# A change to a kernel

A Trainium2 kernel in Tile. Each change is traced through the code before it is run; then its result is given, and at the end why.

## The inputs

From the reference program:

~~~python
kernel_name = 'mk_conv_attn_hybrid_d4_conv_nhwc128_9c205d'
~~~

The reference program's inputs, by name, type and shape:

~~~text
x: float32 [8, 56, 56, 128]
L0_conv_w_in: float32 [128, 128]
L0_conv_b_in: float32 [128]
L0_conv_dw_w: float32 [128, 1, 3, 3]
L0_conv_dw_b: float32 [128]
L0_conv_bn_g: float32 [128]
L0_conv_bn_b: float32 [128]
L0_conv_bn_m: float32 [128]
L0_conv_bn_v: float32 [128]
L0_conv_w_off: float32 [128, 72]
L0_conv_b_off: float32 [72]
L0_conv_w_msk: float32 [128, 36]
L0_conv_b_msk: float32 [36]
L0_conv_w_out: float32 [128, 128]
L0_conv_b_out: float32 [128]
L0_conv_ln1_g: float32 [128]
L0_conv_ln1_b: float32 [128]
L0_conv_w_fc1: float32 [128, 512]
L0_conv_b_fc1: float32 [512]
L0_conv_w_fc2: float32 [512, 128]
L0_conv_b_fc2: float32 [128]
L0_conv_ln2_g: float32 [128]
L0_conv_ln2_b: float32 [128]
L0_conv_gamma1: float32 [128]
L0_conv_gamma2: float32 [128]
L2_attn_W_k: float32 [128, 128]
L2_attn_W_q: float32 [128, 128]
L2_attn_W_v: float32 [128, 128]
L2_attn_W_o: float32 [128, 128]
L2_ffn_gate_w: float32 [64, 128]
L2_ffn_gate_b: float32 [64]
L2_ffn_weight1: float32 [64, 129, 512]
L2_ffn_weight2: float32 [64, 513, 128]
L3_attn_w_in: float32 [384, 128]
L3_attn_w_out: float32 [128, 128]
L3_attn_b_out: float32 [128]
L3_attn_ln_w: float32 [128]
L3_ffn_gate_w: float32 [64, 128]
L3_ffn_gate_b: float32 [64]
L3_ffn_weight1: float32 [64, 129, 512]
L3_ffn_weight2: float32 [64, 513, 128]
~~~

## The kernel

This version passes the check below. Parts that the changes do not touch are left out, as marked.

~~~python
from contextlib import ExitStack
import concourse.bass as bass
import concourse.tile as tile
from concourse import mybir
from concourse._compat import with_exitstack
from concourse.masks import make_identity
F32 = mybir.dt.float32
I32 = mybir.dt.int32
AF = mybir.ActivationFunctionType
ALU = mybir.AluOpType
AX = mybir.AxisListType
PSUM = bass.MemoryType.PSUM
DRAM = bass.MemoryType.DRAM
NB, IH, IW, C = 8, 56, 56, 128
S = IH * IW
T = 112
NT = S // T
# ... lines 18 to 20 left out
KT = -(-S // 128)
PW = IW + 2
GRP, NP, CG = 4, 9, 32
GP = GRP * NP
NPOS = (PW - 2) * PW + PW - 1
PT = -(-NPOS // 128)
XPAD = PT * 128 + PW + 2
VW = IW + 4
PH, PX, NX = 7, 4, 14
SW = PX + 4
KP = (PH + 4) * SW
R4 = 4 * C
WB, WCOLS, WSTEP, WITER, WEPS = 64, NB * S * C // 64, 9, 5, 0.01
WHALF = WCOLS // 2
HD, DK = 8, 16
H3, D3 = 4, 32
E, HID, EG = 64, 512, 4
EPS = 1e-5
SMALL = 60.0
BOUND = 40.0
# ... lines 41 to 47 stand in the diff
    nc = tc.nc
    k = Consts()
    k.ident = pool.tile([128, 128], F32, name="ident")
    make_identity(nc, k.ident)
    k.eps = pool.tile([128, 1], F32, name="eps_col")
    nc.vector.memset(k.eps, EPS)
    k.mhalf = pool.tile([128, 32], F32, name="mhalf")
    nc.vector.memset(k.mhalf, -0.5)
    k.ones = pool.tile([1, 128], F32, name="ones_row")
    nc.vector.memset(k.ones, 1.0)
    k.ones_c = pool.tile([128, 1], F32, name="ones_col")
    nc.vector.memset(k.ones_c, 1.0)
    k.rows4 = pool.tile([EG, EG, 32], F32, name="rows4")
    nc.vector.tensor_copy(k.rows4, k.ident[:EG, :EG].unsqueeze(2).to_broadcast([EG, EG, 32]))
    k.rows4 = k.rows4.rearrange("p a b -> p (a b)")
    return k
def row_bc(nc, pool, ap, parts, name):
    t = pool.tile([parts, ap.shape[-1]], F32, name=name)
    nc.sync.dma_start(t, ap.partition_broadcast(parts))
    return t
def col(nc, pool, ap, name):
    n = ap.shape[0] // 128
    t = pool.tile([128, n], F32, name=name)
    with nc.allow_non_contiguous_dma(reason="a small vector over the partitions"):
# ... lines 72 to 87 left out
def transpose_group(nc, k, ps, tag, dst, src, copy):
    p = ps.tile([128, GT, T], F32, tag=tag, name="p_tr")
    for i in range(GT):
        nc.tensor.transpose(p[:, i, :], src[:, i, :], k.ident[:T, :T])
    copy(dst, p.rearrange("p a b -> p (a b)"))
def conv_layer(tc, k, x, w, z):
    nc = tc.nc
    n_batch = x.shape[0]
    with ExitStack() as ctx:
        cp = ctx.enter_context(tc.tile_pool(name="l0c", bufs=1))
        dp = ctx.enter_context(tc.tile_pool(name="l0d", bufs=1, space=DRAM))
# ... lines 99 to 104 left out
        q.w_in = cp.tile([C, C], F32, name="w_in")
        nc.sync.dma_start(q.w_in, w["w_in"])
        q.b_in = cp.tile([1, C], F32, name="b_in")
        nc.sync.dma_start(q.b_in, w["b_in"].unsqueeze(0))
        q.w_out = cp.tile([C, C], F32, name="w_out")
        nc.sync.dma_start(q.w_out, w["w_out"])
        q.w1 = cp.tile([C, R4], F32, name="w1")
        nc.sync.dma_start(q.w1, w["w_fc1"])
        q.w2 = cp.tile([C, 4, C], F32, name="w2")
        nc.sync.dma_start(q.w2, w["w_fc2"].rearrange("(f p) c -> p f c", p=128))
        q.b1 = col(nc, cp, w["b_fc1"], "b1")
        q.b_out = col(nc, cp, w["b_out"], "b_out")
        q.b2 = col(nc, cp, w["b_fc2"], "b2")
        q.scl, q.sft = [], []
        for i in ("1", "2"):
            gam = row_bc(nc, cp, w["gamma" + i], T, "gam" + i)
            g = row_bc(nc, cp, w[f"ln{i}_g"], T, "lng" + i)
            b = row_bc(nc, cp, w[f"ln{i}_b"], T, "lnb" + i)
# ... lines 123 to 126 left out
        far = cp.tile([T, 2 * n_batch], F32, name="far")
        near = cp.tile([1, 1], I32, name="near")
        with ExitStack() as pre:
            ip = pre.enter_context(tc.tile_pool(name="l0i", bufs=1))
            hp = pre.enter_context(tc.tile_pool(name="l0h", bufs=2))
            ps = pre.enter_context(tc.tile_pool(name="l0p", bufs=8, space=PSUM))
# ... lines 133 to 167 left out
            for i in range(2):
                xp = ip.tile([C, PW, PW], F32, name=f"xp{i}")
                nc.gpsimd.memset(xp, 0.0)
                images.append(xp)
            for n in range(n_batch):
# ... lines 173 to 176 left out
                xp = images[n % 2]
                for g in range(NG):
# ... lines 179 to 185 left out
                    nc.scalar.copy(xp[:, 1 + 8 * g : 9 + 8 * g, 1 : IW + 1], p)
                pj = hp.tile([IH, IW, C], F32, name="pj")
                for u in range(0, IW, GT):
# ... lines 189 to 196 left out
                    for i in range(GT):
                        nc.tensor.matmul(
                            p[:, i],
                            xp[:, 1 : IH + 1, 1 + u + i],
                            q.w_in,
# ... lines 202 to 210 left out
                acc = hp.tile([C, IH, IW], F32, name="acc")
                for j in range(9):
                    view = xp[:, j // 3 : j // 3 + IH, j % 3 : j % 3 + IW]
                    if j == 0:
                        nc.vector.tensor_scalar(acc, view, dw[:, 0:1], None, ALU.mult)
                    else:
                        nc.vector.scalar_tensor_tensor(
                            acc, view, dw[:, j : j + 1], acc, ALU.mult, ALU.add
                        )
                hT = hp.tile([C, PH, PX, T // NX, NX], F32, name="hT")
                a4 = acc.rearrange("p (a r) (b s) -> p r a b s", r=PH, s=PX)
# ... lines 222 to 284 left out
def sample_near(tc, k, q, n_batch):
    nc = tc.nc
    with ExitStack() as ctx:
        bp = ctx.enter_context(tc.tile_pool(name="snb", bufs=1))
        op = ctx.enter_context(tc.tile_pool(name="sno", bufs=1))
        xp = ctx.enter_context(tc.tile_pool(name="snx", bufs=3))
        hp = ctx.enter_context(tc.tile_pool(name="snh", bufs=1))
        rp = ctx.enter_context(tc.tile_pool(name="snr", bufs=2))
        wp = ctx.enter_context(tc.tile_pool(name="snw", bufs=2))
        ps = ctx.enter_context(tc.tile_pool(name="sns", bufs=4, space=PSUM))
        pst = ctx.enter_context(tc.tile_pool(name="snt", bufs=2, space=PSUM))
        psp = ctx.enter_context(tc.tile_pool(name="snp", bufs=2, space=PSUM))
# ... lines 297 to 304 left out
        def weights(n):
            nc.gpsimd.memset(windows[:, :, :, : 5 * GRP], 0.0)
            for r0 in range(0, PH, 2):
                n_r = min(2, PH - r0)
                om = rp.tile([T, 2 * PX, 3 * GP], F32, name="om")[:, : n_r * PX]
                nc.sync.dma_start(om, q.om[n, :, r0 * PX : (r0 + n_r) * PX])
                yield
                mask_softmax(nc, rp, om)
# ... lines 313 to 331 left out
                for p in range(NP):
                    i, j = p // 3, p % 3
                    pr = rp.tile([T, 2 * PX, 3, 3 * GRP], F32, name="pr")[:, : n_r * PX]
# ... lines 335 to 352 left out
        def sample(n):
            px = None
            for m in range(0, T, 16):
                p = psp.tile([C, 16, NT], F32, tag="p", name="p_smp")
                for i in range(16):
                    cy, cx = (m + i) // NX, (m + i) % NX
                    if cx == 0:
                        px = xp.tile([KP, NX, C], F32, name="px")
# ... lines 361 to 366 left out
                    for g in range(GRP):
                        ch = slice(CG * g, CG * g + CG)
# ... lines 369 to 377 left out
        def finish(n, r, xt, zt):
            p = ps.tile([C, QC], F32, tag="m", name="p_y")
            nc.tensor.matmul(
                p,
                q.w_out,
# ... lines 383 to 437 left out
def mlp(tc, k, q, wp, ps, n, r, yT, xt, zt):
# ... lines 439 to 441 left out
    def back(src):
        p = ps.tile([T, GT, C], F32, tag="m", name="p_tok")
        for i in range(GT):
            nc.tensor.transpose(p[:, i], src[:, i * T : (i + 1) * T], k.ident)
# ... lines 446 to 477 left out
def sample_any(tc, k, q, x, n):
    nc = tc.nc
    with ExitStack() as ctx:
        bp = ctx.enter_context(tc.tile_pool(name="sab", bufs=1))
        wp = ctx.enter_context(tc.tile_pool(name="saw", bufs=1))
        ps = ctx.enter_context(tc.tile_pool(name="sap", bufs=6, space=PSUM))
        idx = bp.tile([T, NT, GP], I32, name="idx")
        wt = bp.tile([T, NT, GP, 4], F32, name="wt4")
        with tc.tile_pool(name="sac", bufs=1) as tp:
            corner_table(tc, k, q, x, n, tp, ps)
        with tc.tile_pool(name="saa", bufs=1) as tp:
# ... lines 489 to 493 left out
        for g in range(NG):
# ... lines 495 to 524 left out
            nc.tensor.matmul(p, q.w_out, sT, start=True, stop=True)
# ... lines 526 to 529 left out
def corner_table(tc, k, q, x, n, bp, ps):
# ... lines 531 to 535 left out
    xp = bp.tile([C, XPAD], F32, name="xp")
    nc.vector.memset(xp, 0.0)
    xpi = xp[:, : PW * PW].rearrange("p (y x) -> p y x", x=PW)
# ... lines 539 to 555 left out
    for i in range(PT):
        p = ps.tile([128, 4, C], F32, tag="m", name="p_tab")
        for c in range(4):
            at = i * 128 + (c // 2) * PW + c % 2
            nc.tensor.matmul(
                p[:, c, :], xp[:, at : at + 128], q.w_in, start=True, stop=False
# ... lines 562 to 570 left out
        src = p.rearrange("p c (g d) -> p g c d", g=GRP)
        for g in range(GRP):
            if (i + g) % 2:
                nc.vector.tensor_copy(sb[:, g], src[:, g])
            else:
                nc.scalar.copy(sb[:, g], src[:, g])
# ... lines 577 to 582 left out
def corners(tc, q, n, bp, idx, wt):
# ... lines 584 to 592 left out
    py = bp.tile([T, 1], F32, name="py")
# ... lines 594 to 633 left out
    at_i = bp.tile([T, 2 * NT * GP], I32, name="at_i", tag="tmp")
# ... lines 635 to 638 left out
    over = bp.tile([T, 2 * NT * GP], F32, name="over", tag="tmp")
# ... lines 640 to 643 left out
    rest = bp.tile([T, 2, NT, GP], F32, name="rest", tag="tmp")
# ... lines 645 to 663 left out
def whiten_layer(tc, k, z, y):
# ... lines 665 to 670 left out
    with ExitStack() as ctx:
        bp = ctx.enter_context(tc.tile_pool(name="l1b", bufs=1))
        wp = ctx.enter_context(tc.tile_pool(name="l1w", bufs=3))
        sp = ctx.enter_context(tc.tile_pool(name="l1s", bufs=2))
        ps = ctx.enter_context(tc.tile_pool(name="l1p", bufs=3, space=PSUM))
        ps1 = ctx.enter_context(tc.tile_pool(name="l1p1", bufs=1, space=PSUM))
        ps2 = ctx.enter_context(tc.tile_pool(name="l1p2", bufs=2, space=PSUM))
# ... lines 678 to 688 left out
        for h in range(2):
            rows = slice(h * WB, (h + 1) * WB)
# ... lines 691 to 732 left out
        sq = bp.tile([WB, WB], F32, name="sq")
        nc.vector.tensor_tensor(sq, a, a, ALU.mult)
        ssum = bp.tile([WB, 1], F32, name="ssum")
        nc.vector.tensor_reduce(ssum, sq, AX.X, ALU.add)
# ... lines 737 to 796 left out
def load_tokens(nc, dst, src):
    nc.sync.dma_start(dst, src.rearrange("(t p) c -> p t c", p=T))
def norm_and_transpose(nc, k, pool, ps, tag, x, xn, xT):
    mv, rs = norm_stats(nc, k, pool, x, NT, "nt")
    for t in range(NT):
        normalize(nc, xn[:, t], x[:, t], mv, rs, t)
    for g in range(NG):
        transpose_group(
# ... lines 805 to 809 left out
            xn[:, g * GT : (g + 1) * GT],
# ... lines 811 to 814 left out
def attention_keys(tc, k, w, yv, kT_out, va_out, low, bias, small, sels):
    nc = tc.nc
    n_b = yv.shape[0]
    with ExitStack() as ctx:
        cp = ctx.enter_context(tc.tile_pool(name="akc", bufs=1))
        zero = cp.tile([128, S], F32, name="zero")
# ... lines 821 to 826 left out
        ps = ctx.enter_context(tc.tile_pool(name="akp", bufs=6, space=PSUM))
        vas = []
        for i in range(2):
            va = cp.tile([128, 2, KT, 4, 32], F32, name=f"va{i}")
# ... lines 831 to 834 left out
        tops = cp.tile([128, n_b], F32, name="tops")
        wk = w.wk.rearrange("p h d -> p (h d)")
        for n in range(n_b):
# ... lines 838 to 846 left out
            for g in range(NG):
                xn = bp.tile([T, GT, C], F32, name="xn")
                for i in range(GT):
                    normalize(nc, xn[:, i], t_sb[:, g * GT + i], mv, rs, g * GT + i)
                transpose_group(
                    nc, k, ps, "m", xT[:, g * QC : (g + 1) * QC], xn, nc.scalar.copy
                )
            kT = bp.tile([128, 2, S], F32, name="kT", bufs=1)
            for g in range(2):
                for c in range(NG):
                    cols = slice(c * QC, (c + 1) * QC)
# ... lines 858 to 886 left out
            sq = bp.tile([128, 2 * KT * 4, DK], F32, name="sq", bufs=1)
            v = va.rearrange("p g t j d -> p (g t j) d")[:, :, :DK]
            nc.gpsimd.tensor_tensor(sq, v, v, ALU.mult)
            top = bp.tile([128, 2 * KT * 4], F32, name="top")
            nc.vector.tensor_reduce(top, sq, AX.X, ALU.add)
            nc.vector.tensor_reduce(tops[:, n : n + 1], top, AX.X, ALU.max)
        col = cp.tile([128, 1], F32, name="top_c")
# ... lines 894 to 896 left out
        one = cp.tile([1, 1], F32, name="top_1")
# ... lines 898 to 901 left out
        nc.vector.tensor_scalar(small, low[:1], -SMALL, None, ALU.is_ge)
# ... lines 903 to 971 left out
        nc.vector.tensor_scalar(
            got[:, j], got[:, j], mv[:, j, :1], rs[:, j : j + 1], ALU.subtract, ALU.mult
        )
    nc.vector.tensor_reduce(pool, got.rearrange("p j c -> p c j"), AX.X, ALU.add)
    yield "pe"
    p = ps.tile([C, 2, E], F32, tag="a", name="p_pool")
    nc.tensor.transpose(p.rearrange("c h e -> c (h e)"), pool, k.ident)
    nc.vector.tensor_copy(x_out, p)
class Block:
    def __init__(self, n, g, j, steps):
        self.n, self.g, self.j, self.steps = n, g, j, steps
def attend(tc, k, w, bias, y, kT_in, va_in, t_out, gate, pool_out, sel_out):
    nc = tc.nc
    n_b = y.shape[0]
    gate_w, gate_b = gate
    yf = y.rearrange("n h w c -> n (h w) c")
    with ExitStack() as ctx:
        ctx.enter_context(tc.manual_schedule(engines={mybir.EngineType.PE}))
# ... lines 990 to 997 stand in the diff
        psm = ctx.enter_context(tc.tile_pool(name="atm", bufs=1, space=PSUM))
        first = first_rows(nc, bp)
        wo = bp.tile([128, 2, C], F32, name="wo")
        nc.gpsimd.memset(wo, 0.0)
        for g in range(2):
            for j in range(4):
                a = 64 * g + DK * j
                nc.sync.dma_start(wo[32 * j : 32 * j + DK, g], w.wo[a : a + DK])
        parts = [(n, g) for n in range(n_b) for g in range(2)]
        steps = []
        for n, g in parts:
            for j in range(NJ):
                kinds = [("off", [t]) for t in range(4 * j)]
                kinds += [("own", [t]) for t in range(4 * j, 4 * j + 4)]
                kinds += [("own", [KT - 1])]
                steps.append(Block(n, g, j, kinds))
            kinds = [("own", list(range(t, t + 8))) for t in range(0, KT - 1, 8)]
            steps.append(Block(n, g, NJ, kinds + [("own", [KT - 1])]))
        keys, accs, exps, later, pend = {}, {}, {}, [], []
        def load(n, g, c):
            if c < NJ:
                kT = kp.tile([128, QB], F32, name="kT")
# ... lines 1020 to 1024 left out
            nc.sync.dma_start(kT, kT_in[n, g, :, c * QB : c * QB + m])
            nc.sync.dma_start(
                va.rearrange("p t j d -> p (t j d)"),
                va_in[n, g, :, c * QB : c * QB + tiles * 128],
# ... lines 1029 to 1038 left out
        def scores(b, i):
            kind, ts = b.steps[i]
            q = keys[b.n, b.g, b.j][0]
            width = q.shape[1]
            m = min(128, S - 128 * ts[0])
            ss = [pss.tile([128, 2, QB], F32, tag="s", name="p_s") for _ in range(2)]
            for u, t in enumerate(ts):
                for j in range(4):
                    nc.tensor.matmul(
                        ss[j // 2][:m, j % 2, u * width : (u + 1) * width],
                        key_tile(b.n, b.g, t, j),
                        q[32 * j : 32 * j + 32],
                        start=True,
                        stop=True,
                    )
            es = []
            for s in ss:
                e = ep.tile([128, 2, QB], F32, name="e")
                cols = slice(0, len(ts) * width)
                nc.scalar.activation(e[:m, :, cols], s[:m, :, cols], AF.Exp, bias=bias[:m])
                es.append(e)
            exps[b, i] = es
            if kind == "off":
                turn(b, i, es)
        turned = {}
# ... lines 1064 to 1085 stand in the diff
            width = keys[b.n, b.g, b.j][0].shape[1]
            m = min(128, S - 128 * ts[0])
            for u, t in enumerate(ts):
                for j in range(4):
                    nc.tensor.matmul(
                        av[32 * j : 32 * j + 32, :width],
                        value_tile(b.n, b.g, t, j),
                        es[j // 2][:m, j % 2, u * width : (u + 1) * width],
                        start=(i == 0 and u == 0),
                        stop=(i == len(b.steps) - 1 and u == len(ts) - 1),
                    )
        def transposed_sums(b, i):
            yt = turned.pop((b, i))
            p = psm.tile([128, QB], F32, tag="a", name="p_t")
            for c in range(4):
                for j in range(4):
                    nc.tensor.matmul(
                        p[32 * j : 32 * j + 32, : QB // 2],
                        value_tile(b.n, b.g, 4 * b.j + c, j),
                        yt[:, :, :, j, c].rearrange("p q a f -> p a q f"),
                        start=(c == 0),
                        stop=(c == 3),
                    )
            half = slice(i % 2 * (QB // 2), (i % 2 + 1) * (QB // 2))
            acc = accs[b.n, b.g, i // 2][:, half]
            nc.vector.tensor_tensor(acc, acc, p[:, : QB // 2], ALU.add)
        def finish(n):
            h = n % 2
            if h == 0:
                prs[n // 2] = bp.tile([128, S], F32, name="pr")
            pr = prs[n // 2]
            for c in range(NJ + 1):
                width = min(QB, S - c * QB)
                m = min(128, width)
                nt = width // m
                rows = slice(c * QB, c * QB + width)
                t_sb = wp.tile([128, 4, C], F32, name="t", bufs=2)
                tg = t_sb[:m, :nt]
# ... lines 1124 to 1130 stand in the diff
                    nc.vector.tensor_tensor(
                        x[:, :, :DK],
                        x[:, :, :DK],
                        r.unsqueeze(2).to_broadcast([128, width // 32, DK]),
                        ALU.mult,
                    )
                    nc.vector.transpose(acc, x.rearrange("p b d -> p (b d)"))
                    yield "any"
                yield "pe"
                p = psm.tile([128, 4, C], F32, tag="a", name="p_o")[:m, :nt]
                for i in range(nt):
                    for g in range(2):
                        nc.tensor.matmul(
                            p[:, i],
                            accs[n, g, c][:, i * m : (i + 1) * m],
                            wo[:, g],
                            start=(g == 0),
                            stop=(g == 1),
                        )
                nc.vector.tensor_tensor(tg, tg, p, ALU.add)
                for g in range(2):
                    del accs[n, g, c]
                at = slice(h * S + c * QB, h * S + c * QB + width)
                nc.sync.dma_start(
                    t_out[n // 2][at].rearrange("(i p) c -> p i c", p=m), tg
                )
                st = wp.tile([128, 4, 6], F32, name="st")
                mv = wp.tile([128, 4, 2], F32, name="mv")
                for i in range(nt):
                    nc.vector.bn_stats(st[:m, i], tg[:, i])
                    nc.vector.bn_aggr(mv[:m, i], st[:m, i])
                rs = wp.tile([128, 4], F32, name="rs")[:m, :nt]
                ms = wp.tile([128, 4], F32, name="ms")[:m, :nt]
                nc.vector.tensor_scalar(rs, mv[:m, :nt, 1], EPS, None, ALU.add)
                nc.gpsimd.tensor_tensor(rs, rs, k.mhalf[:m, :nt], ALU.pow)
                nc.vector.scalar_tensor_tensor(
# ... lines 1167 to 1173 stand in the diff
                        tg[:, i],
                        AF.Identity,
                        bias=ms[:, i : i + 1],
                        scale=rs[:, i : i + 1],
                    )
                yield "any"
                yield "pe"
                p = psm.tile([128, QB], F32, tag="a", name="p_xt")[:, :width]
                for i in range(nt):
                    nc.tensor.transpose(
                        p[:, i * m : (i + 1) * m], xn[:, i], k.ident[:m, :m]
                    )
                xT = wp.tile([C, QB], F32, name="xT")[:, :width]
                nc.scalar.copy(xT, p)
                yield "any"
                yield "pe"
                e = slice(E * h, E * h + E)
                p = psm.tile([128, QB], F32, tag="a", name="p_g")[e, :width]
                nc.tensor.matmul(p, gate_w, xT, start=True, stop=True)
                nc.vector.tensor_scalar(pr[e, rows], p, gate_b[e], None, ALU.add)
# ... lines 1194 to 1212 left out
        def ready(at):
            return pend and at - pend[0][0] >= LAG
        line = [(b, i) for b in steps for i in range(len(b.steps))]
        for c in (0, NJ, 1):
# ... lines 1217 to 1219 left out
        for at, (b, i) in enumerate(line):
# ... lines 1221 to 1224 left out
            if in_part == 60 and (b.n, b.g) != parts[-1]:
                nxt = parts[parts.index((b.n, b.g)) + 1]
                for c in (0, NJ, 1):
                    load(*nxt, c)
            in_part += 1
            if at + 1 < len(line):
                scores(*line[at + 1])
            want = later and wants[0] == "pe"
            if ready(at) and not (turn_taken and want):
                transposed_sums(*pend.pop(0)[1])
                turn_taken = True
                go_on(False)
            else:
                turn_taken = False
                go_on(True)
            if i == 0:
                av = psa.tile([128, QB], F32, tag="av", name="av")
            weighted(b, i, av)
            if b.steps[i][0] == "off" and i % 2:
                pend.append((at, (b, i // 2)))
# ... lines 1245 to 1251 stand in the diff
                if b.j == NJ and b.g == 1:
                    ends.append((at + 8, b.n))
            if ends and ends[0][0] <= at and not any(
                x[1][0].n == ends[0][1] for x in pend
            ):
                later.append(finish(ends.pop(0)[1]))
        while pend:
            transposed_sums(*pend.pop(0)[1])
        for _, n in ends:
            later.append(finish(n))
        while later:
            go_on(True)
def attend_any(tc, k, w, yv, kT_in, va_in, t_out, gate_w, gate_b, pool_out, sel_out):
    nc = tc.nc
    n_b = yv.shape[0]
    with tc.For_i(0, n_b) as n:
        with tc.tile_pool(name="tok1", bufs=1) as tp:
            t = tp.tile([T, NT, C], F32, name="t")
            load_tokens(nc, t, yv[n])
            with ExitStack() as ctx:
# ... lines 1272 to 1276 left out
                psm = ctx.enter_context(tc.tile_pool(name="aam", bufs=2, space=PSUM))
                for g in range(NG):
                    tiles = slice(g * GT, (g + 1) * GT)
# ... lines 1280 to 1282 left out
                    for i in range(GT):
                        nc.tensor.matmul(
                            p[:, i], aT[:, i * T : (i + 1) * T], w.wo, start=True, stop=True
# ... lines 1286 to 1288 left out
            route(tc, k, t, gate_w, gate_b, pool_out[n], sel_out[n])
# ... lines 1290 to 1307 left out
def attention_any(tc, k, w, kT_in, va_in, att, g):
    nc = tc.nc
    with ExitStack() as ctx:
        bp = ctx.enter_context(tc.tile_pool(name="anb", bufs=1))
        wp = ctx.enter_context(tc.tile_pool(name="anw", bufs=3))
        pss = ctx.enter_context(tc.tile_pool(name="ans", bufs=2, space=PSUM))
        psa = ctx.enter_context(tc.tile_pool(name="ana", bufs=2, space=PSUM))
        psm = ctx.enter_context(tc.tile_pool(name="anm", bufs=2, space=PSUM))
# ... lines 1316 to 1325 left out
        for t in range(NT):
            for j in range(4):
                rows = slice(32 * j, 32 * j + DK)
# ... lines 1329 to 1359 left out
        for c in range(NG):
            av = psa.tile([128, QC], F32, tag="av", name="av")
            for t, m in key_tiles():
                for jj in range(2):
                    s = pss.tile([128, 2, 512], F32, tag="s", name="p_s")
                    for u in range(2):
                        rows = slice(32 * (2 * jj + u), 32 * (2 * jj + u) + 32)
# ... lines 1367 to 1398 left out
def route(tc, k, t_sb, gate_w, gate_b, pool_out, sel_out):
    nc = tc.nc
    with ExitStack() as ctx:
        bp = ctx.enter_context(tc.tile_pool(name="rtb", bufs=1))
        wp = ctx.enter_context(tc.tile_pool(name="rtw", bufs=2))
        ps = ctx.enter_context(tc.tile_pool(name="rtp", bufs=4, space=PSUM))
        ps1 = ctx.enter_context(tc.tile_pool(name="rtp1", bufs=1, space=PSUM))
        xn = bp.tile([T, NT, C], F32, name="xn")
        xT = bp.tile([C, S], F32, name="xT")
        norm_and_transpose(nc, k, wp, ps, "m", t_sb, xn, xT)
        pr = bp.tile([E, S], F32, name="pr")
        for c in range(NG):
            cols = slice(c * QC, (c + 1) * QC)
            p = ps.tile([E, QC], F32, tag="m", name="p_g")
            nc.tensor.matmul(p, gate_w, xT[:, cols], start=True, stop=True)
            nc.vector.tensor_scalar(pr[:, cols], p, gate_b, None, ALU.add)
# ... lines 1415 to 1417 left out
        acc = ps1.tile([C, E], F32, name="acc")
        for g in range(NG):
# ... lines 1420 to 1427 left out
            for i in range(GT):
                t = g * GT + i
                nc.tensor.matmul(
                    acc, xn[:, t], sT[:, i], start=(t == 0), stop=(t == NT - 1)
                )
        out = wp.tile([C, E], F32, name="pooled")
        nc.vector.tensor_copy(out, acc)
        nc.sync.dma_start(pool_out, out)
def spread(tc, t_sb, sel_in, out_in):
    nc = tc.nc
    with ExitStack() as ctx:
        bp = ctx.enter_context(tc.tile_pool(name="spb", bufs=1))
        ps = ctx.enter_context(tc.tile_pool(name="spp", bufs=3, space=PSUM))
# ... lines 1441 to 1444 left out
        for g in range(NG):
# ... lines 1446 to 1451 left out
            tiles = slice(g * GT, (g + 1) * GT)
            nc.vector.tensor_tensor(t_sb[:, tiles], t_sb[:, tiles], p, ALU.add)
def linear_context(tc, k, w, t_sb, xT_out, ctx_out, max_out):
    nc = tc.nc
    with ExitStack() as ctx:
        bp = ctx.enter_context(tc.tile_pool(name="lcb", bufs=1))
        wp = ctx.enter_context(tc.tile_pool(name="lcw", bufs=3))
        ps = ctx.enter_context(tc.tile_pool(name="lcp", bufs=4, space=PSUM))
        ps1 = ctx.enter_context(tc.tile_pool(name="lcp1", bufs=1, space=PSUM))
        xn = bp.tile([T, NT, C], F32, name="xn")
        xT = bp.tile([C, S], F32, name="xT")
        norm_and_transpose(nc, k, wp, ps, "m", t_sb, xn, xT)
        nc.sync.dma_start(xT_out, xT)
        part = bp.tile([C, NG], F32, name="part")
        for c in range(NG):
            p = ps.tile([C, QC], F32, tag="m", name="p_k")
            nc.tensor.matmul(
                p, w.w_in[:, C : 2 * C], xT[:, c * QC : (c + 1) * QC], start=True, stop=True
# ... lines 1470 to 1478 left out
        acc = ps1.tile([C, C + 1], F32, name="acc")
        for t in range(NT):
            p = ps.tile([T, 2 * C], F32, tag="m", name="p_kv")
            nc.tensor.matmul(
                p, xT[:, t * T : (t + 1) * T], w.w_in[:, C:], start=True, stop=False
# ... lines 1484 to 1490 left out
            nc.tensor.matmul(acc, ek, v, start=(t == 0), stop=(t == NT - 1))
        out = bp.tile([C, C + 1], F32, name="out")
        nc.vector.tensor_copy(out, acc)
        nc.scalar.dma_start(ctx_out, out)
def context_weights(tc, k, w, pool, ctx_in, max_in):
# ... lines 1496 to 1498 left out
    with ExitStack() as ctx:
        bp = ctx.enter_context(tc.tile_pool(name="cwb", bufs=1))
        ps = ctx.enter_context(tc.tile_pool(name="cwp", bufs=1, space=PSUM))
# ... lines 1502 to 1519 left out
        for h in range(H3):
            r = slice(h * D3, (h + 1) * D3)
# ... lines 1522 to 1529 left out
        nc.tensor.matmul(p, blkT, w.w_out, start=True, stop=True)
        nc.vector.tensor_copy(cw, p)
    return cw
def linear_attention(tc, k, w, cw, t_sb, xT_in):
    nc = tc.nc
    G = GT * H3
    with ExitStack() as ctx:
        bp = ctx.enter_context(tc.tile_pool(name="lab", bufs=1))
        wp = ctx.enter_context(tc.tile_pool(name="law", bufs=3))
        ps = ctx.enter_context(tc.tile_pool(name="lap", bufs=6, space=PSUM))
# ... lines 1540 to 1542 left out
        for g in range(NG):
            p = ps.tile([T, GT, C], F32, tag="m", name="p_q")
            for i in range(GT):
                t = g * GT + i
                nc.tensor.matmul(
                    p[:, i], xT[:, t * T : (t + 1) * T], w.w_in[:, :C], start=True, stop=True
# ... lines 1549 to 1598 left out
def expert_layer(tc, k, wp, x, weight1, weight2, out, between=None):
    nc = tc.nc
    n_b = out.shape[0]
    with ExitStack() as ctx:
        cp = ctx.enter_context(tc.tile_pool(name="elc", bufs=1))
        hp = ctx.enter_context(tc.tile_pool(name="elh", bufs=2))
        ps = ctx.enter_context(tc.tile_pool(name="elp", bufs=2, space=PSUM))
        o_all = cp.tile([128, E // EG, C], F32, name="o_all")
        def group(g):
            e0 = g * EG
            es = slice(e0, e0 + EG)
# ... lines 1610 to 1625 left out
            for i in range(EG):
                r = slice(32 * i, 32 * i + 32)
                nc.tensor.matmul(p[r], x[:, e0 + i], w1[:, i], start=True, stop=False)
            for i in range(EG):
                r = slice(32 * i, 32 * i + 32)
# ... lines 1631 to 1641 left out
            for f in range(4):
                for i in range(EG):
                    r = slice(32 * i, 32 * i + 32)
# ... lines 1645 to 1647 left out
            for i in range(EG):
                r = slice(32 * i, 32 * i + 32)
# ... lines 1650 to 1663 left out
def spread_group(nc, pool, p, g, sel_in, oe):
# ... lines 1665 to 1669 left out
    for b, a, m in runs:
        rows = slice(E * (b % 2), E * (b % 2) + E)
# ... lines 1672 to 1674 left out
    for i in range(TG):
        b = (g * TG + i) * 128 // S
        rows = slice(E * (b % 2), E * (b % 2) + E) if len(runs) == 1 else slice(0, 2 * E)
# ... lines 1678 to 1696 left out
def bounded_sums(tc, k, w, t, sel_in, oe_in, qT_out, total):
    nc = tc.nc
    with ExitStack() as ctx:
        bp = ctx.enter_context(tc.tile_pool(name="bsb", bufs=1))
        sp = ctx.enter_context(tc.tile_pool(name="bss", bufs=3))
        wp = ctx.enter_context(tc.tile_pool(name="bsw", bufs=3))
        ps = ctx.enter_context(tc.tile_pool(name="bsp", bufs=3, space=PSUM))
        ps2 = ctx.enter_context(tc.tile_pool(name="bsq", bufs=2, space=PSUM))
        ps1 = ctx.enter_context(tc.tile_pool(name="bsa", bufs=1, space=PSUM))
        xns = []
        for i in range(4):
            xn = bp.tile([128, TG, 132], F32, name=f"xn{i}")
            nc.gpsimd.memset(xn[:, :, C : C + 1], 1.0)
            xns.append(xn)
        acc = ps1.tile([C, C + 1], F32, name="acc")
        oe = load_experts(nc, bp, oe_in)
        def group(g):
# ... lines 1714 to 1719 left out
            xn = xns[g % 4]
            for i in range(TG):
                nc.gpsimd.tensor_scalar(
                    xn[:, i, :C],
# ... lines 1724 to 1731 left out
            for i in range(TG):
                nc.tensor.transpose(p[:, i], xn[:, i, :C], k.ident)
# ... lines 1734 to 1737 left out
            for i in range(TG):
                nc.tensor.matmul(
                    p[:, i], xT[:, i], w.w_in[:, : 2 * C], start=True, stop=True
# ... lines 1741 to 1744 left out
            for i in range(TG):
                nc.tensor.matmul(
                    acc,
                    e[:, i, C:],
                    xn[:, i, : C + 1],
# ... lines 1750 to 1777 left out
        nc.vector.tensor_copy(total, acc)
def output_weights(tc, k, w, total, cw2):
    nc = tc.nc
    with ExitStack() as ctx:
        bp = ctx.enter_context(tc.tile_pool(name="owb", bufs=1))
        ps = ctx.enter_context(tc.tile_pool(name="owp", bufs=1, space=PSUM))
# ... lines 1784 to 1790 left out
        nc.tensor.matmul(p, uT, w.w_in[:, 2 * C :], start=True, stop=True)
        blk = bp.tile([C, C], F32, name="blk")
        nc.vector.memset(blk, 0.0)
        for h in range(H3):
            r = slice(h * D3, (h + 1) * D3)
# ... lines 1796 to 1803 left out
        nc.tensor.matmul(p, blkT, w.w_out, start=True, stop=True)
# ... lines 1805 to 1811 left out
def outputs_and_routes(tc, k, w, cw2, gate, t, qT_in, t_out, sel_out, x):
    nc = tc.nc
    gate_w, gate_b = gate
    HT = 2 * S // 128
    with ExitStack() as ctx:
# ... lines 1817 to 1819 left out
        wp = ctx.enter_context(tc.tile_pool(name="orw", bufs=3))
        ps = ctx.enter_context(tc.tile_pool(name="orp", bufs=4, space=PSUM))
        ps2 = ctx.enter_context(tc.tile_pool(name="orq", bufs=2, space=PSUM))
# ... lines 1823 to 1827 left out
        def group(g):
            cols = slice(g * TG * 128, (g + 1) * TG * 128)
# ... lines 1830 to 1835 left out
            sq = wp.tile([128, C], F32, name="sq")
            rs = wp.tile([128, TG], F32, name="rs")
            for i in range(TG):
                nc.scalar.activation(
                    sq, p[:, i, :C], AF.Square, accum_out=rs[:, i : i + 1]
# ... lines 1841 to 1858 left out
            xn = wp.tile([128, TG, C], F32, name="xn")
            for i in range(TG):
                nc.gpsimd.tensor_scalar(
                    xn[:, i],
# ... lines 1863 to 1870 left out
            for i in range(TG):
                nc.tensor.transpose(p[:, i], xn[:, i], k.ident)
# ... lines 1873 to 1877 left out
            for b, a, m in pieces(g * TG * 128, TG * 128):
                if b // 2 not in prs:
                    prs[b // 2] = pp.tile([128, S], F32, name="pr")
                r = slice(E * (b % 2), E * (b % 2) + E)
                nc.tensor.matmul(
                    p[r, at : at + m], gate_w, xT[:, at : at + m], start=True, stop=True
                )
                nc.scalar.activation(
# ... lines 1886 to 1888 left out
                    bias=gate_b[r],
# ... lines 1890 to 1899 left out
        for g in range(NTT // TG):
            flight.append(group(g))
            advance(flight, len(flight))
            advance(late, len(late))
        while flight or late:
            advance(flight, len(flight))
            advance(late, len(late))
def last_spread(tc, k, t, sel_in, oe_in, out):
    nc = tc.nc
    ov = flat_tiles(out)
    with ExitStack() as ctx:
        sp = ctx.enter_context(tc.tile_pool(name="lss", bufs=3))
        ps = ctx.enter_context(tc.tile_pool(name="lsp", bufs=6, space=PSUM))
        bp = ctx.enter_context(tc.tile_pool(name="lsb", bufs=1))
        oe = load_experts(nc, bp, oe_in)
        def group(g):
            tg = t[:, g * TG : (g + 1) * TG]
            p = ps.tile([128, TG, C], F32, tag="a", name="p_s")
            yield from spread_group(nc, sp, p, g, sel_in, oe)
# ... lines 1919 to 1928 stand in the diff
        top = pool.tile([1, 2], F32, name="kb_top")
        nc.vector.tensor_reduce(top[:, :1], p, AX.X, ALU.max)
        nc.vector.tensor_scalar(top[:, :1], top[:, :1], C * 1.01, 1e-30, ALU.mult, ALU.add)
        nc.gpsimd.tensor_tensor(top[:, 1:], top[:, :1], k.mhalf[:1, :1], ALU.pow)
        nc.vector.tensor_tensor(top[:, :1], top[:, :1], top[:, 1:], ALU.mult)
        nc.vector.tensor_scalar(small, top[:, :1], BOUND, None, ALU.is_le)
# ... lines 1935 to 1952 stand in the diff
    t = pool.tile([C, E], F32, name=name)
    nc.vector.tensor_copy(t, p)
    b = pool.tile([2 * E, 1], F32, name=name + "_b")
    with nc.allow_non_contiguous_dma(reason="one bias on each partition"):
        nc.sync.dma_start(b[:E], gate_b.unsqueeze(1))
        nc.sync.dma_start(b[E:], gate_b.unsqueeze(1))
    return t, b
def token_layers(tc, k, a, y, out):
    nc = tc.nc
    n_b = out.shape[0]
    with ExitStack() as ctx:
        cp = ctx.enter_context(tc.tile_pool(name="tlc", bufs=1))
        dp = ctx.enter_context(tc.tile_pool(name="tld", bufs=1, space=DRAM))
        t_a = dp.tile([n_b, S, C], F32, name="t_a")
        t_b = dp.tile([n_b, S, C], F32, name="t_b")
        t_c = dp.tile([n_b, S, C], F32, name="t_c")
        kT_d = dp.tile([n_b, 2, 128, S], F32, name="kT_d")
        va_d = dp.tile([n_b, 2, 128, KT * 128], F32, name="va_d")
        xT_d = dp.tile([n_b, C, S], F32, name="xT_d")
        ctx_d = dp.tile([n_b, C, C + 1], F32, name="ctx_d")
        max_d = dp.tile([n_b, C, 1], F32, name="max_d")
        sel_f = [dp.tile([n_b * E * S, 1], F32, name=f"sel_d{i}") for i in range(2)]
        sel_d = [
            a.rearrange("(n e s) o -> n e (s o)", n=n_b, e=E) for a in sel_f
        ]
# ... lines 1978 to 1997 stand in the diff
        w.b_out2 = row_bc(nc, cp, a["L3_attn_b_out"], 128, "b_out")
        w.ln_w2 = row_bc(nc, cp, a["L3_attn_ln_w"], 128, "ln_w")
# ... lines 2000 to 2006 stand in the diff
        low = cp.tile([128, 1], F32, name="low")
        bias = cp.tile([128, 1], F32, name="bias")
        small = cp.tile([1, 1], I32, name="small")
        attention_keys(tc, k, w, yv, kT_d, va_d, low, bias, small, sel_f)
        qT_d = dp.tile([C, n_b * S], F32, name="qT_d")
        t_q = [dp.tile([2 * S, C], F32, name=f"t_q{i}") for i in range(n_b // 2)]
        t_p = [dp.tile([2 * S, C], F32, name=f"t_p{i}") for i in range(n_b // 2)]
        pairs = t_a.rearrange("(m h) s c -> m (h s) c", h=2)
        taken = nc.values_load(small[0:1, 0:1], min_val=0, max_val=1)
        with tc.If(taken > 0) as both:
            attend(tc, k, w, bias, y, kT_d, va_d, t_q, gates[0], pool_d[0], sel_f[0])
        with both.Else():
            gw, gb = gates[0]
            attend_any(tc, k, w, yv, kT_d, va_d, t_a, gw, gb[:E], pool_d[0], sel_d[0])
            for m in range(n_b // 2):
                nc.sync.dma_start(t_q[m], pairs[m])
        tp = ctx.enter_context(tc.tile_pool(name="tlt", bufs=1))
        t = tp.tile([128, NTT, C], F32, name="t_all")
# ... lines 2025 to 2038 left out
        with tc.tile_pool(name="tle", bufs=3) as ep:
# ... lines 2040 to 2049 left out
        bounded = nc.values_load(fits[0:1, 0:1], min_val=0, max_val=1)
# ... lines 2051 to 2082 left out
        with tc.tile_pool(name="tlf", bufs=3) as ep:
# ... lines 2084 to 2088 left out
def conv_attn_hybrid_kernel(ctx, tc, a, out):
    cp = ctx.enter_context(tc.tile_pool(name="const", bufs=1))
    dp = ctx.enter_context(tc.tile_pool(name="between", bufs=1, space=DRAM))
    n_b = a["x"].shape[0]
    k = make_consts(tc, cp)
# ... lines 2094 to 2099 left out
_L0 = [
    "w_in", "b_in", "dw_w", "dw_b", "bn_g", "bn_b", "bn_m", "bn_v", "w_off", "b_off",
    "w_msk", "b_msk", "w_out", "b_out", "ln1_g", "ln1_b", "w_fc1", "b_fc1", "w_fc2",
    "b_fc2", "ln2_g", "ln2_b", "gamma1", "gamma2",
]
_FFN = ["gate_w", "gate_b", "weight1", "weight2"]
_INS = (
    ["x"]
    + [f"L0_conv_{n}" for n in _L0]
    + ["L2_attn_W_k", "L2_attn_W_o"]
    + [f"L2_ffn_{n}" for n in _FFN]
    + [f"L3_attn_{n}" for n in ("w_in", "w_out", "b_out", "ln_w")]
# ... lines 2112 to 2134 left out
~~~

## The check

Each version is built for the chip and then run in the instruction-level simulator with its race detector on. The run must end, and the outputs must be finite and agree with the reference within bounds. A version can fail by a data race, a semaphore race, a deadlock, NaN or inf, wrong values, a read of memory that it has not written, or a refusal by the build. The simulator fills memory that was never written with NaN and refuses most reads of bytes that still belong to an earlier tile. Tile gives a tile its slot at its first write; tiles of one tag take their slots in the order in which the code first writes them, while other ready work may be reordered; a deadlock over slots is found when the kernel is built.

## Change 1, to the kernel above

~~~diff
--- before.py
+++ after.py
@@ -41,7 +41,11 @@
 TG, NTT = 4, NB * S // 128
 QB, NJ = 512, S // 512
 REST = S - NJ * QB
-LAG = 3
+LAG = 5
+MOVES = (
+    (0, 1), (2, 3), (1, 0), (3, 2), (0, 2), (2, 0),
+    (1, 3), (3, 1), (0, 3), (3, 0), (1, 2), (2, 1),
+)
 class Consts:
     pass
 def make_consts(tc, pool):
@@ -990,8 +994,9 @@
         kp = ctx.enter_context(tc.tile_pool(name="atk", bufs=9))
         bp = ctx.enter_context(tc.tile_pool(name="atb", bufs=1))
         ep = ctx.enter_context(tc.tile_pool(name="ate", bufs=6))
-        xp = ctx.enter_context(tc.tile_pool(name="atx", bufs=3))
-        ap = ctx.enter_context(tc.tile_pool(name="atc", bufs=16))
+        xp = ctx.enter_context(tc.tile_pool(name="atx", bufs=2))
+        yp = ctx.enter_context(tc.tile_pool(name="aty", bufs=3))
+        ap = ctx.enter_context(tc.tile_pool(name="atc", bufs=15))
         wp = ctx.enter_context(tc.tile_pool(name="atw", bufs=1))
         pss = ctx.enter_context(tc.tile_pool(name="ats", bufs=3, space=PSUM))
         psa = ctx.enter_context(tc.tile_pool(name="ata", bufs=1, space=PSUM))
@@ -1064,22 +1069,25 @@
         def turn(b, i, es):
             a = i % 2
             if a == 0:
-                turned[b, i // 2] = xp.tile([128, 4, 2, 4, 4, 32], F32, name="y")
-            into = turned[b, i // 2]
-            x = xp.tile([128, 4, 4, 4, 32], F32, name="x")
+                x = xp.tile([128, 4, 2, 4, 4, 32], F32, name="x")
+                turned[b, i // 2] = x
+            x = turned[b, i // 2]
             for h, e in enumerate(es):
                 nc.vector.transpose(
-                    x[:, :, 2 * h : 2 * h + 2].rearrange("p q h b f -> p (h b) q f"),
+                    x[:, :, a, 2 * h : 2 * h + 2].rearrange("p q h b f -> p (h b) q f"),
                     e.rearrange("p h (b q f) -> p (h b) q f", b=4, q=4),
                 )
+            if a == 0:
+                return
+            into = yp.tile([128, 4, 2, 4, 4, 32], F32, name="y")
+            turned[b, i // 2] = into
+            for u, v in MOVES:
+                nc.sync.dma_start(
+                    into[32 * v : 32 * v + 32, u], x[32 * u : 32 * u + 32, v]
+                )
             for u in range(4):
-                for v in range(4):
-                    src = x[32 * u : 32 * u + 32, v]
-                    dst = into[32 * v : 32 * v + 32, u, a]
-                    if u == v:
-                        nc.gpsimd.tensor_copy(dst, src)
-                    else:
-                        nc.sync.dma_start(dst, src)
+                r = slice(32 * u, 32 * u + 32)
+                nc.gpsimd.tensor_copy(into[r, u], x[r, u])
         def weighted(b, i, av):
             kind, ts = b.steps[i]
             es = exps.pop((b, i))
@@ -1124,7 +1132,8 @@
                 nc.sync.dma_start(tg, yf[n, rows].rearrange("(i p) c -> p i c", p=m))
                 for g in range(2):
                     acc = accs[n, g, c]
-                    x = wp.tile([128, QB // 32, 32], F32, name="turned")[:, : width // 32]
+                    x = wp.tile([128, QB // 32, 32], F32, tag="xn", name="turned")
+                    x = x[:, : width // 32]
                     nc.vector.transpose(x.rearrange("p b d -> p (b d)"), acc)
                     r = wp.tile([128, QB // 32], F32, name="r")[:, : width // 32]
                     nc.vector.reciprocal(r, x[:, :, DK])
@@ -1167,7 +1176,7 @@
                     ms, mv[:m, :nt, 0], -1.0, rs, ALU.mult, ALU.mult
                 )
                 yield "any"
-                xn = wp.tile([128, 4, C], F32, name="xn")[:m, :nt]
+                xn = wp.tile([128, 4, C], F32, tag="xn", name="xn")[:m, :nt]
                 for i in range(nt):
                     nc.scalar.activation(
                         xn[:, i],
@@ -1245,7 +1254,7 @@
             if i == len(b.steps) - 1:
                 width = min(QB, S - b.j * QB)
                 acc = ap.tile(
-                    [128, width], F32, name=f"acc{width}", bufs=16 if b.j < NJ else 3
+                    [128, width], F32, name=f"acc{width}", bufs=15 if b.j < NJ else 3
                 )
                 nc.vector.tensor_copy(acc, av[:, :width])
                 accs[b.n, b.g, b.j] = acc
@@ -1919,10 +1928,10 @@
             nc.vector.tensor_tensor(tg, tg, p, ALU.add)
             nc.scalar.dma_start(ov[:, g * TG : (g + 1) * TG], tg)
         staggered(group(g) for g in range(NTT // TG))
-def key_bound(tc, k, w, pool, small):
+def key_bound(tc, k, w, pool, tmp, small):
     nc = tc.nc
     with tc.tile_pool(name="kbp", bufs=1, space=PSUM) as ps:
-        sq = pool.tile([C, 2 * C], F32, name="kb_sq")
+        sq = tmp.tile([C, 2 * C], F32, name="kb_sq")
         nc.vector.tensor_tensor(sq, w.w_in[:, : 2 * C], w.w_in[:, : 2 * C], ALU.mult)
         p = ps.tile([1, 2 * C], F32, name="p_kb")
         nc.tensor.matmul(p, k.ones_c, sq, start=True, stop=True)
@@ -1935,18 +1944,18 @@
         p = ps.tile([128, 1], F32, name="p_kc")
         nc.tensor.matmul(p, k.ones, top[:, :1], start=True, stop=True)
         nc.vector.tensor_scalar(w.bound, p, -1.0, None, ALU.mult)
-def transposed(nc, k, pool, ps, ap, name):
+def transposed(nc, k, pool, tmp, ps, ap, name):
     m = ap.shape[0] // 128
     t = pool.tile([128, m * 128], F32, name=name)
-    raw = pool.tile([128, m, 128], F32, name=name + "_raw")
+    raw = tmp.tile([128, m, 128], F32, name=name + "_raw")
     nc.sync.dma_start(raw, ap.rearrange("(m p) c -> p m c", p=128))
     for i in range(m):
         p = ps.tile([128, 128], F32, tag="tr", name="p_tr")
         nc.tensor.transpose(p, raw[:, i], k.ident)
         nc.vector.tensor_copy(t[:, i * 128 : (i + 1) * 128], p)
     return t
-def gate_weights(nc, k, pool, ps, gate_w, gate_b, name):
-    raw = pool.tile([E, C], F32, name=name + "_raw")
+def gate_weights(nc, k, pool, tmp, ps, gate_w, gate_b, name):
+    raw = tmp.tile([E, C], F32, name=name + "_raw")
     nc.sync.dma_start(raw, gate_w)
     p = ps.tile([C, E], F32, tag="tr", name="p_tr")
     nc.tensor.transpose(p, raw, k.ident[:E, :E])
@@ -1978,20 +1987,23 @@
         pool_d = [dp.tile([n_b, C, E], F32, name=f"pool_d{i}") for i in range(2)]
         oe_d = [dp.tile([n_b, E, C], F32, name=f"oe_d{i}") for i in range(2)]
         w = Consts()
-        with tc.tile_pool(name="tlp", bufs=2, space=PSUM) as ps:
-            wkT = transposed(nc, k, cp, ps, a["L2_attn_W_k"], "wkT")
+        with (
+            tc.tile_pool(name="tlp", bufs=2, space=PSUM) as ps,
+            tc.tile_pool(name="tlr", bufs=1) as rp,
+        ):
+            wkT = transposed(nc, k, cp, rp, ps, a["L2_attn_W_k"], "wkT")
             w.wk = cp.tile([C, HD, 32], F32, name="wk")
             nc.vector.memset(w.wk, 0.0)
             nc.vector.tensor_copy(
                 w.wk[:, :, :DK], wkT.rearrange("p (h d) -> p h d", h=HD)
             )
             w.wv = wkT
-            w.wo = transposed(nc, k, cp, ps, a["L2_attn_W_o"], "wo")
-            w.w_in = transposed(nc, k, cp, ps, a["L3_attn_w_in"], "w_in")
-            w.w_out = transposed(nc, k, cp, ps, a["L3_attn_w_out"], "w_out")
+            w.wo = transposed(nc, k, cp, rp, ps, a["L2_attn_W_o"], "wo")
+            w.w_in = transposed(nc, k, cp, rp, ps, a["L3_attn_w_in"], "w_in")
+            w.w_out = transposed(nc, k, cp, rp, ps, a["L3_attn_w_out"], "w_out")
             gates = [
                 gate_weights(
-                    nc, k, cp, ps, a[f"L{i}_ffn_gate_w"], a[f"L{i}_ffn_gate_b"], f"gate{i}"
+                    nc, k, cp, rp, ps, a[f"L{i}_ffn_gate_w"], a[f"L{i}_ffn_gate_b"], f"gate{i}"
                 )
                 for i in (2, 3)
             ]
@@ -2000,7 +2012,8 @@
         w.b_out, w.ln_w = w.b_out2[:T], w.ln_w2[:T]
         w.bound = cp.tile([128, 1], F32, name="bound")
         fits = cp.tile([1, 1], I32, name="fits")
-        key_bound(tc, k, w, cp, fits)
+        with tc.tile_pool(name="tlk", bufs=1) as rp:
+            key_bound(tc, k, w, cp, rp, fits)
         w.one16 = cp.tile([128, 1], F32, name="one16")
         nc.vector.tensor_reduce(w.one16, k.ident[:, DK::32], AX.X, ALU.add)
         yv = y.rearrange("n h w c -> n (h w) c")
~~~

### Trace

1. Hunks in diff order.
   - `LAG` goes from 3 to 5, and `MOVES` lists block pairs.
   - In `attend`, `xp` has bufs 2, a new pool `yp` has bufs 3, and `ap` goes from 16 to 15.
   - `turn` transposes two steps into one `x` of [128,4,2,4,4,32], then fills one `y` on the odd step.
   - In `finish`, the `turned` and `xn` tiles share tag "xn" in `wp` (bufs 1).
   - The acc tag of width 512 gets 15 slots.
   - `key_bound`, `transposed` and `gate_weights` take scratch from a short-lived pool, `tlr` or `tlk`.

2. Does `MOVES` cover all blocks? Its pairs are 01, 23, 10, 32, 02, 20, 13, 31, 03, 30, 12, 21: twelve distinct pairs with u≠v. The loop `for u in range(4)` adds 00, 11, 22, 33. All 16 blocks of `y` are written before `transposed_sums` reads them. The Pool copies are SBUF to SBUF, 32 partitions starting at 0, 32, 64 or 96, with no PSUM operand.

3. Is the layout the same? Before, `into[32v.., u, a] = x[32u.., v]` moved [32,4,4,32]. Now `into[32v.., u] = x[32u.., v]` moves [32,2,4,4,32], and a is the first free dimension on both sides. The transpose output `x[:, :, a, 2h:2h+2]` has strides q 1024, h 128, b 32, f 1. The group (h b) still merges to step 32, count 8, giving [128,8,4,32], which matches the input from `e`. The reader `yt[:, :, :, j, c]` is untouched.

4. Are both halves of `x` written before the moves? Off steps number 4j in a block, always even, so a=0 then a=1 come in pairs inside one block. At a=0 `turned[b, i // 2]` holds x; at a=1 the same tile is taken, transposed into, then the entry is replaced by `into`. `transposed_sums(b, i)` pops that key only after `pend.append` on the odd step. Off steps have t<4j, hence m=128 and width 512, so the whole of `e` is written.

5. Slots of `y` against LAG 5, with the PE in code order. Number the steps of a long off run from 0, pair k being steps 2k and 2k+1. `scores(2k+1)` is traced in iteration 2k, which writes y(k). The pend entry is made at 2k+1 and is ready at 2k+6. In that iteration `scores(2k+7)` comes first and asks for y(k+3), while y(k) is released just after. Does that close a cycle? y(k+3) is written by DMA and Pool only. The PE's sums of y(k) need y(k) itself, whose slot came from y(k-3), released in iteration 2k. No PE instruction before the release needs y(k+3). The scheduler only holds back those DMAs and Pool copies.

6. Does holding y hold x, then e, then the PE? Transposes of pair k need x(k-2) free, so y(k-2) filled, so y(k-5) released in iteration 2k-4. `scores(T)` needs three `p_s` slots: the first exp of step T-1 must be done. That exp takes the e slot of step T-4, needing `weighted(T-4)` and the transpose of step T-4. With T-4 in pair k, the scores sit in iteration T-1≥2k+3, after 2k-4. `weighted(T)` needs e of step T-3 gone, and that chain ends in releases already issued too. No cycle.

7. Does the pop ever slip? After a pop at 2k+6, `turn_taken` is True; at 2k+7 nothing is ready and it goes False; the next pop is at 2k+8. At a block end five own steps follow, so the queue drains. At the end of j=5 the last pair enters nine iterations before the part's last step and leaves four before it. Keys of this part are still in use there, so the longer lag does not cross a part. The printed part of `load` does not show the slot use in full, but no use moves past the part's end.

8. Acc slots, 15 instead of 16. Blocks have 5, 9, 13, 17, 21, 25 and 4 steps, 94 per part. An image makes 12 wide accs. After image n ends at step z, the next image's accs come at z+5, z+14, z+27, z+44, z+65, z+90. The fourth is the 16th live one and needs (n,0,0) released. `finish(n)` enters `later` at z+8, and the `p_o` matmul of chunk 0 comes after two "any" yields and a "pe". The calls from z+9 to z+44 number 36, at most about half of them `go_on(False)`. The next needs (n,1,0), also of chunk 0, by z+65. The body of `go_on` is left out; on the printed calls the margin is tens of steps. The last wide acc of image n+1, near z+184, needs (n,0,4), a chunk-4 tile. It closes, with the reservation that lines 1194 to 1212 are not printed.

9. Does `transposed_sums` find its acc? It adds to `accs[b.n, b.g, i // 2]` with i//2<b.j, copied at an earlier block's end. `finish` waits while `pend` has image n, so the larger LAG loses no sum.

10. Tag "xn" with one slot: first writes run x(g=0), x(g=1), xn, then the next chunk. Each x ends at `nc.vector.transpose(acc, ...)`, before the next first write. xn is last read by PE transposes, traced before the next chunk's x. Both tiles are 2048 bytes. For width 64, only `x[:, :2]` and `xn[:64, :1]` are touched, and both are written first. No stale bytes are read.

11. Space in `attend`: x was 3×8192 and y 3×16384, 73728 together. Now 2×16384+3×16384=81920, up 8192. Acc gives back 2048, `turned` 2048. Scratch leaving `cp`: raws 512+512+1536+512 and two gates at 512, which is 4096, plus `kb_sq` 1024, so 5120. Net is -1024 bytes. PSUM in `attend` is unchanged: 3×2+1+1=8 banks.

12. Scratch lifetimes: the raws feed transposes that end inside `tlr`, and `kb_sq` feeds a matmul inside `tlk`; what persists (`t`, `b`, `top`) stays in `cp`. Raw names differ, so bufs 1 shares nothing. `cp` tiles are taken while an inner pool is open, as `bp` does for `pr` beneath `ep` and `wp`. Every printed caller passes the new argument.

13. DMA ordering: the twelve moves hit disjoint blocks and come after the Vector transposes. The Trainium skill's DMA page says only the full completion count means the data landed; Tile attaches those waits to the readers of `y`. Runs are 4 KiB, far below the descriptor limit.

14. Weighing: the riskiest new access is y(k+3) asked for before y(k) is released in the same iteration. The fact that only DMA and Pool wait there, and that `transposed_sums.pop` of y(k) depends on nothing newer, closes it. What remains is the acc count against the unprinted `go_on`. The forecast is a pass.

Verdict before the run: it passes the check (chance of passing: 83 in 100).

### Result

The version passed the check. It also gave the right result on a Trainium2 chip.

## Why change 1 passed

A near version was refused by the build:

~~~text
ValueError: Not enough space for pool "atw" with 11.8125 kb per partition, max_allocated=0 in MemoryType.SB. There was 3.84375 kb per partition left
  Pool allocated at kernel.py:1000
  line 2140, in kernel: conv_attn_hybrid_kernel(tc, args, out)
~~~

From that version to this one (the hunks that bear on the fault; one other is left out):

~~~diff
--- before.py
+++ after.py
@@ -1133,5 +1133,6 @@
                 for g in range(2):
                     acc = accs[n, g, c]
-                    x = wp.tile([128, QB // 32, 32], F32, name="turned")[:, : width // 32]
+                    x = wp.tile([128, QB // 32, 32], F32, tag="xn", name="turned")
+                    x = x[:, : width // 32]
                     nc.vector.transpose(x.rearrange("p b d -> p (b d)"), acc)
                     r = wp.tile([128, QB // 32], F32, name="r")[:, : width // 32]
@@ -1176,5 +1177,5 @@
                 )
                 yield "any"
-                xn = wp.tile([128, 4, C], F32, name="xn")[:m, :nt]
+                xn = wp.tile([128, 4, C], F32, tag="xn", name="xn")[:m, :nt]
                 for i in range(nt):
                     nc.scalar.activation(
@@ -1254,5 +1255,5 @@
                 width = min(QB, S - b.j * QB)
                 acc = ap.tile(
-                    [128, width], F32, name=f"acc{width}", bufs=16 if b.j < NJ else 3
+                    [128, width], F32, name=f"acc{width}", bufs=15 if b.j < NJ else 3
                 )
                 nc.vector.tensor_copy(acc, av[:, :width])
@@ -1928,8 +1929,8 @@
             nc.scalar.dma_start(ov[:, g * TG : (g + 1) * TG], tg)
         staggered(group(g) for g in range(NTT // TG))
-def key_bound(tc, k, w, pool, small):
+def key_bound(tc, k, w, pool, tmp, small):
     nc = tc.nc
     with tc.tile_pool(name="kbp", bufs=1, space=PSUM) as ps:
-        sq = pool.tile([C, 2 * C], F32, name="kb_sq")
+        sq = tmp.tile([C, 2 * C], F32, name="kb_sq")
         nc.vector.tensor_tensor(sq, w.w_in[:, : 2 * C], w.w_in[:, : 2 * C], ALU.mult)
         p = ps.tile([1, 2 * C], F32, name="p_kb")
@@ -1944,8 +1945,8 @@
         nc.tensor.matmul(p, k.ones, top[:, :1], start=True, stop=True)
         nc.vector.tensor_scalar(w.bound, p, -1.0, None, ALU.mult)
-def transposed(nc, k, pool, ps, ap, name):
+def transposed(nc, k, pool, tmp, ps, ap, name):
     m = ap.shape[0] // 128
     t = pool.tile([128, m * 128], F32, name=name)
-    raw = pool.tile([128, m, 128], F32, name=name + "_raw")
+    raw = tmp.tile([128, m, 128], F32, name=name + "_raw")
     nc.sync.dma_start(raw, ap.rearrange("(m p) c -> p m c", p=128))
     for i in range(m):
@@ -1954,6 +1955,6 @@
         nc.vector.tensor_copy(t[:, i * 128 : (i + 1) * 128], p)
     return t
-def gate_weights(nc, k, pool, ps, gate_w, gate_b, name):
-    raw = pool.tile([E, C], F32, name=name + "_raw")
+def gate_weights(nc, k, pool, tmp, ps, gate_w, gate_b, name):
+    raw = tmp.tile([E, C], F32, name=name + "_raw")
     nc.sync.dma_start(raw, gate_w)
     p = ps.tile([C, E], F32, tag="tr", name="p_tr")
@@ -1987,6 +1988,9 @@
         oe_d = [dp.tile([n_b, E, C], F32, name=f"oe_d{i}") for i in range(2)]
         w = Consts()
-        with tc.tile_pool(name="tlp", bufs=2, space=PSUM) as ps:
-            wkT = transposed(nc, k, cp, ps, a["L2_attn_W_k"], "wkT")
+        with (
+            tc.tile_pool(name="tlp", bufs=2, space=PSUM) as ps,
+            tc.tile_pool(name="tlr", bufs=1) as rp,
+        ):
+            wkT = transposed(nc, k, cp, rp, ps, a["L2_attn_W_k"], "wkT")
             w.wk = cp.tile([C, HD, 32], F32, name="wk")
             nc.vector.memset(w.wk, 0.0)
@@ -1995,10 +1999,10 @@
             )
             w.wv = wkT
-            w.wo = transposed(nc, k, cp, ps, a["L2_attn_W_o"], "wo")
-            w.w_in = transposed(nc, k, cp, ps, a["L3_attn_w_in"], "w_in")
-            w.w_out = transposed(nc, k, cp, ps, a["L3_attn_w_out"], "w_out")
+            w.wo = transposed(nc, k, cp, rp, ps, a["L2_attn_W_o"], "wo")
+            w.w_in = transposed(nc, k, cp, rp, ps, a["L3_attn_w_in"], "w_in")
+            w.w_out = transposed(nc, k, cp, rp, ps, a["L3_attn_w_out"], "w_out")
             gates = [
                 gate_weights(
-                    nc, k, cp, ps, a[f"L{i}_ffn_gate_w"], a[f"L{i}_ffn_gate_b"], f"gate{i}"
+                    nc, k, cp, rp, ps, a[f"L{i}_ffn_gate_w"], a[f"L{i}_ffn_gate_b"], f"gate{i}"
                 )
                 for i in (2, 3)
@@ -2009,5 +2013,6 @@
         w.bound = cp.tile([128, 1], F32, name="bound")
         fits = cp.tile([1, 1], I32, name="fits")
-        key_bound(tc, k, w, cp, fits)
+        with tc.tile_pool(name="tlk", bufs=1) as rp:
+            key_bound(tc, k, w, cp, rp, fits)
         w.one16 = cp.tile([128, 1], F32, name="one16")
         nc.vector.tensor_reduce(w.one16, k.ident[:, DK::32], AX.X, ALU.add)
~~~

The tightest place is SBUF inside `attend`. The new `turn` needs `x` and `y` of 4·2·4·4·32 floats, 16384 bytes each: 2 + 3 slots make 81920 bytes per partition, against 3·(16384 + 8192) = 73728 before, so 8192 more.

The near version carries that growth without all the savings. Its message gives 11.8125 KiB wanted by "atw" and 3.84375 KiB left, so 8160 bytes short. The differing lines return:
- `bufs=15` for the wide acc: 2048.
- `tag="xn"` on both tiles: one 2048-byte slot less, so "atw" wants 9.8125 KiB.
- The raws moved to `tlr`: 512 + 512 + 1536 + 512 + 2·512 = 4096.
- `kb_sq` moved to `tlk`: 1024.

That is 9216 bytes, 1056 more than the shortage; 10.84375 KiB is then left for 9.8125. The scratch counts because `cp` stays open through `attend`, while `tlr` and `tlk` close before it.

The shared tag holds because `nc.vector.transpose(acc, ...)` last reads `x` before `xn` is first written. The rule, that open pools must fit together in a partition, comes from the message; the sizes come from the code.

The trace in hindsight. Step 11 decided it: +8192 − 2048 − 2048 − 5120 = −1024, and the starting kernel already fitted. By the message that kernel had 8192 − 8160 = 32 bytes spare. One clause of step 6 is wrong: `scores(T)` takes two of the three `p_s` slots, not three. Its consequence still holds, because the second tile reuses the slot that the first exp of step T-1 reads. 

Step 8 rests on the left-out body of `go_on`. The 21st acc, at z+121, needs (n,1,2), a chunk-2 tile; the step does not test this demand. The pass settles that 15 slots give no build deadlock. Step 10 also rests on `go_on`, which decides whether two `finish` generators interleave on the one-slot tag; the pass settles this for the build. Step 7 rests partly on `load`, which is not fully printed. The chip run gave the right result too.

To carry over. When a change enlarges tiles in a nearly full scope, sum the byte change over every pool still open there, outer constant pools included, and check that each tile put on a shared one-slot tag is last read before the next is first written.
